# A change to a kernel

A Trainium2 kernel in raw Bass. Each change is traced through the code before it is run; then its result is given, and at the end why.

## The inputs

From the reference program:

~~~python
kernel_name = 'mk_conv_seq_d4_conv_nchw16_r4_045031'
~~~

The reference program's inputs, by name, type and shape:

~~~text
x: float32 [16, 16, 32, 32]
L0_conv_pn_g: float32 [1024]
L0_conv_pn_b: float32 [1024]
L0_conv_Wqk_p: float32 [1024, 2048]
L0_conv_Wv_p: float32 [1024, 1024]
L0_conv_conv_p_w: float32 [128, 1, 3, 3]
L0_conv_conv_p_b: float32 [128]
L0_conv_Wout_p: float32 [1024, 1024]
L0_conv_pln_g: float32 [1024]
L0_conv_pln_b: float32 [1024]
L0_conv_Wqk_w: float32 [1024, 2048]
L0_conv_wn_g: float32 [16384]
L0_conv_wn_b: float32 [16384]
L0_conv_Wv_w: float32 [16384, 1024]
L0_conv_conv_w_w: float32 [128, 1, 3, 3]
L0_conv_conv_w_b: float32 [128]
L0_conv_Wout_w: float32 [1024, 16384]
L1_conv_w1: float32 [16, 16, 3, 3]
L1_conv_b1: float32 [16]
L1_conv_w2: float32 [16, 16, 3, 3]
L1_conv_b2: float32 [16]
L2_conv_w1: float32 [16, 16, 3, 3]
L2_conv_b1: float32 [16]
L2_conv_w2: float32 [16, 16, 3, 3]
L2_conv_b2: float32 [16]
L3_conv_alpha_param: float32 []
L3_conv_beta_param: float32 []
~~~

## The kernel

This version passes the check below. Parts that the changes do not touch are left out, as marked.

~~~python
from contextlib import ExitStack
import concourse.bass as bass
from concourse import mybir
F32 = mybir.dt.float32
ALU = mybir.AluOpType
ACT = mybir.ActivationFunctionType
AX = mybir.AxisListType
P = 128
B, C, S = 16, 16, 32
HEADS = 8
PS = 8
PPW = S // PS
TOK = B * PPW * PPW
PD = PS * PS * C
WD = S * S * C
DH = PD // HEADS
KC = PD // P
TT = TOK // P
NBLK = TT * HEADS
BL = B // TT
G = 4
RG = S // G
WP = S + 2
ROWF = WP * B
ROW = S * B
NSLOT = 4
SLOTF = KC * 1024
HALFF = SLOTF // 2
PREFIX = ["q", "V0", "V1", "V2", "V3", "V4", "k", "V5", "V6", "V7", "v", "wq", "V8", "V9", "wk", "V10", "o",
          "V11", "V12", "V13", "V14", "V15"]
NV = WD // P // KC
NO = WD // 1024
STEPS = 10
NCH = 4
CC = C // NCH
EARLY = 24
SLOTS = STEPS * NCH
LN_EPS, D_EPS, DT = 1e-5, 1e-6, 0.01
LN2 = 0.6931471805599453
NCONV = 4
WS = 2
EDGES = (0, 6, 12, 18, 24, 28, 32)
SLOTS_OF = tuple(e // WS for e in EDGES[1:])
WAVES = len(SLOTS_OF)
NPIECE = 4
QUAD = 32
def columns(w, layer):
    return (0 if w == 0 else EDGES[w] - 1 - layer), (S if w == WAVES - 1 else EDGES[w + 1] - 1 - layer)
CONV_INSIDE = {3: (0, 0), 4: (0, 1), 5: (0, 2), 6: (1, 0), 7: (1, 1), 8: (1, 2), 9: (2, 0), 10: (2, 1), 11: (2, 2),
               12: (3, 0), 13: (3, 2), 14: (4, 1), 15: (4, 3)}
CONV_AHEAD = {14: (4, 0)}
CONV_AFTER = {5: [(0, 3)], 8: [(1, 3)], 11: [(2, 3)], 12: [(3, 1)], 13: [(3, 3)], 14: [(4, 2)],
              15: [(5, layer) for layer in range(NCONV)]}
CONV_ORDER = [c for s_ in range(NO) for c in [d[s_] for d in (CONV_AHEAD, CONV_INSIDE) if s_ in d] + CONV_AFTER.get(s_, [])]
assert CONV_ORDER == [(w, layer) for w in range(WAVES) for layer in range(NCONV)]
def halo_rows(eng, copy, shifts, w, layer, source, waits, halo_sem):
    a_, b_ = columns(w, layer)
    src, halo = source
    at = slice(a_ * B, b_ * B)
    cols = lambda part, g0, g1, dw: src[part, g0:g1, a_ + dw:b_ + dw, :].rearrange("p g w b -> p g (w b)")
    for semaphore, count in waits:
        eng.wait_ge(semaphore, count)
    for dw in shifts:
        copy(halo[dw * QUAD:(dw + 1) * QUAD, 1:G, at], cols(slice(P - QUAD, P), 0, G - 1, dw)).then_inc(halo_sem, 1)
    for n, dw in enumerate(shifts):
        eng.wait_ge(halo_sem, (w * NCONV + layer) * 2 * len(shifts) + n + 1)
        copy(halo[dw * QUAD:dw * QUAD + C, 0:G - 1, at], cols(slice(0, C), 1, G, dw)).then_inc(halo_sem, 1)
def parts(x):
    return [(2, S)] if x < NCH - 1 else [(2, S // 2 + 1), (S // 2 + 1, S)]
def early_columns(half):
    return (EARLY, S) if half else (0, EARLY)
def conv_done(w, layer):
    return w * NCONV // 2 + layer // 2 + 1
PARAMS = [("pn_g", KC), ("pn_b", KC), ("pln_g", KC), ("pln_b", KC), ("wn_g", P), ("wn_b", P),
# ... lines 75 to 79 left out
    _at += _w
NPARAM = _at
UX = ((1, "SV"), (-1, "-SV"))
UY = ((0, "2DV"), (1, "DV"), (-1, "DV"))
UXY = ((2, "DS"), (1, "2DS"), (-1, "-2DS"), (-2, "-DS"))
UYY = ((0, "6DD"), (1, "4DD"), (-1, "4DD"), (2, "DD"), (-2, "DD"))
UXX = ((0, "-2SS"), (2, "SS"), (-2, "SS"))
MATS = ["SV", "-SV", "DV", "2DV", "SS", "-2SS", "DS", "2DS", "-2DS", "-DS", "DD", "4DD", "6DD"]
NF = (S - 2) * B
EDGE_BANK = (3, 4, 0, 1)
MIXED, OUTER, STEP = 2, 3, 7
ONE, MINUS_TWO, ALPHA, BETA = range(2 * len(MATS), 2 * len(MATS) + 4)
NVM = (BETA + 1) * S
TURNS = NCH - 1
SEL = 2 * S - RG
class Slot:
    def __init__(self, k):
        self.k, self.q, self.live = k, k % 2, 1 <= k <= SLOTS
        self.i, self.c = (k - 1) // NCH, (k - 1) % NCH
        self.first = self.i == 0
def build(nc, x_patch, x_window, x_conv, params, wqk_p, wv_p, wout_p, wqk_w, wv_w, wout_w,
          conv_band, conv_halo, vmats, edge, select, image, out):
    with ExitStack() as ctx:
        def sb(name, cols):
            return ctx.enter_context(nc.sbuf_tensor(name, [P, cols], F32))
        def sem(name):
            return ctx.enter_context(nc.semaphore(name))
# ... lines 107 to 119 left out
        bank = ctx.enter_context(nc.psum_tensor("bank", [P, 8, 512], F32))
        def par(name):
            a, b = COL[name]
            return prm[:, a:b]
# ... lines 124 to 140 left out
        at = [0]
        def sm(cols):
            at[0] += cols
            return small[:, at[0] - cols:at[0]]
# ... lines 145 to 153 left out
        dt_ab = sm(2)
        wft = sm(KC * 2 * B)
        ld_patch, ld_prm, ld_win, ld_img = sem("ld_patch"), sem("ld_prm"), sem("ld_win"), sem("ld_img")
        ld_half = [sem(f"ld_half{r}") for r in range(2 * NSLOT)]
        ld_band, ld_vm, ld_edge, ld_sel = sem("ld_band"), sem("ld_vm"), sem("ld_edge"), sem("ld_sel")
        pe = {n: sem("pe_" + n) for n in (
            "slot_used", "patch_mean", "patch_var", "win_mean", "pool", "win_var", "pl_mean", "pl_var", "qkv",
            "scores", "vt", "pt", "attn", "out", "ds", "conv", "fld1", "fld2", "fldxy", "step", "hn", "edge", "chunk")}
        ve = {n: sem("ve_" + n) for n in (
            "order", "consts", "patch_centred", "fl", "pool_sums", "win_sums", "win_centred", "win_sq_sums", "xw", "pl_sums",
            "pl_sq_sums", "pln", "negmax", "prob", "pf", "dsl", "stage", "conv", "bank_turn", "img",
            "clip1", "clipxy", "clip2", "slope", "outer", "khk", "khh", "u", "pad", "scales", "mats", "fin", "halo", "u_in", "band")}
        ac = {n: sem("ac_" + n) for n in (
            "order", "patch_sq", "patch_std", "fl", "win_sq", "win_std", "pl_std", "qkv", "vt", "exp", "pt", "rows",
            "wwk", "wv", "conv", "p2", "sqr", "sqxy", "lnw", "psq", "w15", "ln", "invk", "invh", "low", "high", "x3",
            "halo", "u_in")}
        po = {n: sem("po_" + n) for n in ("zero", "bandz", "padz", "cxy", "m", "num", "cross", "clip_k", "clip_h")}
        st_image, ld_u = sem("st_image"), [sem(f"ld_u{c}") for c in range(NCH)]
        ld_turn = [[sem(f"ld_turn{t}_{c}") for c in range(NCH)] for t in range(1, NCH)]
        ld_last, st_out = [sem(f"ld_last{n}") for n in range(NPIECE)], sem("st_out")
        block = ctx.enter_context(nc.Block())
        CB = (RG + 2) * C
        bands = reg_c[:, 0:3 * NCONV * CB].rearrange("p (m n) -> p m n", n=CB)
        hmats = xw[:, 0:2 * NCONV * P].rearrange("p (m n) -> p m n", n=P)
        NB, NH = 3 * NCONV * 3 * C, NCONV * C
# ... lines 179 to 181 left out
        def halo_source(layer):
            return (xa4, halo_of[0]) if layer % 2 == 0 else (xb4, halo_of[1])
        def halo_waits(w, layer):
            if layer == 0:
                return [(ve["stage"], SLOTS_OF[w]), (po["zero"], 4)]
            before = ve if layer % 2 == 0 else ac
            return [(before["conv"], conv_done(w, layer - 1))]
        la = [0]
        def arena(cols):
            la[0] += cols
            return ring[:, la[0] - cols:la[0]]
        u = [reg_a[:, x * ROWF:(x + 1) * ROWF] for x in range(3)] + [reg_g[:, 0:ROWF]]
        u3 = lambda c: u[c].rearrange("p (w b) -> p w b", b=B)
        x3 = arena(NCH * ROW).rearrange("p (x n) -> p x n", x=NCH)
        edge_m = arena(P)
        dual = lambda cols: [arena(cols) for _ in range(2)]
        vm, sel = arena(NVM), arena(C * SEL)
        turned = arena(TURNS * NCH * ROWF).rearrange("p (t c n) -> p t c n", t=TURNS, c=NCH)
        u_in = lambda c: u[c][:, B:(S + 1) * B]
        u_half = lambda c, half: u[c][:, B + early_columns(half)[0] * B:B + early_columns(half)[1] * B]
        f01, f34, mix = dual(2 * NF), dual(2 * NF), dual(NF)
        p2, cxy, cross, mxy, sqm, num, slope, lnw = (dual(NF) for _ in range(8))
        ab, den, inv_h, kh = dual(2 * NF), dual(2 * NF), dual(NF), dual(2 * NF)
        clip_k, clip_h, low = dual(NF), dual(NF), dual(NF)
        assert la[0] <= NSLOT * SLOTF
        def bank_set(q):
            return 5 - 5 * q
        def pair(q):
            return bank[:, bank_set(q):bank_set(q) + 2, 0:NF]
        def mat(n, quad):
            return vm[quad * QUAD:(quad + 1) * QUAD, n * S:(n + 1) * S]
        def half_ready(eng, k, h):
            eng.wait_ge(ld_half[2 * (k % NSLOT) + h], 16 * (k // NSLOT + 1))
        k1 = len(PREFIX)
        thin_kinds = [kind for kind in PREFIX if kind[0] in "Vw"]
        U_W = 2 * (max(thin_kinds.index("wq"), thin_kinds.index("wk")) + 1)
        U_V = 2 * len(thin_kinds)
        U_ALL = U_V + 2 * NO
        def released(k, h):
            kind = PREFIX[k] if k < k1 else None
            if kind in ("q", "k", "v"):
                return pe["qkv"], 4 * ("q", "k", "v").index(kind) + 2 * (h + 1)
            if kind == "o":
                return pe["out"], 2 * (h + 1)
            return pe["slot_used"], 2 * (thin_kinds.index(kind) if kind else len(thin_kinds) + k - k1) + h + 1
        @block.sync
        def _(sp):
# ... lines 229 to 257 left out
            sp.wait_ge(pe["slot_used"], U_ALL)
            sp.dma_start(vm[:, 0:ALPHA * S], vmats).then_inc(ld_vm, 16)
            sp.dma_start(sel, select).then_inc(ld_sel, 16)
            sp.dma_start(edge_m, edge).then_inc(ld_edge, 16)
# ... lines 262 to 269 left out
            def turn(c):
                for t in range(1, NCH):
                    cut_ = QUAD * t
                    sp.dma_start(turned[cut_:P, t - 1, c, :], u[c][0:P - cut_, :]).then_inc(ld_turn[t - 1][c], 16)
                    sp.dma_start(turned[0:cut_, t - 1, c, :], u[c][P - cut_:P, :]).then_inc(ld_turn[t - 1][c], 16)
# ... lines 275 to 289 left out
        def _(te):
            def all_sum(dst, src, ready, value, signal):
                te.wait_ge(ready, value)
                te.matmul(dst, ones[:, :], src, start=True, stop=True).then_inc(pe[signal], 1)
# ... lines 294 to 324 left out
            def v_slot(s):
                k = PREFIX.index(f"V{s}")
                thin(k, lambda c: xw[:, (s * KC + c) * B:(s * KC + c) * B + 2 * B], 7, 0, s == 0, False)
            def keep_busy(times):
                for _ in range(times):
                    te.matmul(bank[:, 6, :], ones[:, :], prm[:, 0:512], start=True, stop=True)
# ... lines 331 to 346 left out
            def w_slot(kind):
                te.wait_ge(ve["pln"], 1)
                thin(PREFIX.index(kind), lambda c: pln[:, c * 2 * B:(c + 1) * 2 * B], 6, 256 * ("wq", "wk").index(kind), True, True)
# ... lines 350 to 422 left out
            def conv(w, layer):
# ... lines 424 to 437 left out
                for dw in range(3):
                    te.matmul(out_(0, G), bands[:, layer * 3 + dw, C:C + P], src[:, :, a_ + dw:b_ + dw, :],
                              start=(dw == 0), stop=False, skip_group_check=True)
                te.wait_ge(ac["halo"], 2 * (w * NCONV + layer + 1))
                te.wait_ge(ve["halo"], 4 * (w * NCONV + layer + 1))
                te.matmul(out_(0, G - 1), hmats[0:6 * C, layer, :], halo[0:6 * C, 0:G - 1, a_ * B:b_ * B],
                          start=False, stop=True, skip_group_check=True)
                te.matmul(out_(G - 1, G), hmats[0:6 * C, layer + NCONV, :], halo[0:6 * C, G - 1, a_ * B:b_ * B],
                          start=False, stop=True, skip_group_check=True).then_inc(pe["conv"], 1)
            for s_ in range(NO):
                i, m = s_ // NSLOT, s_ % NSLOT
                te.wait_ge(ve["bank_turn"], s_ + 1)
                if s_ == SLOTS_OF[0]:
                    te.wait_ge(ve["band"], 2 * G + 3)
                if s_ in CONV_AHEAD:
                    conv(*CONV_AHEAD[s_])
# ... lines 454 to 466 left out
            def stencil(field, a, t, terms, n):
                off, m = terms[n]
                m = MATS.index(m) + (0 if a.first else len(MATS))
                whole = (u[a.c] if t == 0 else turned[:, t - 1, a.c, :]).rearrange("p (w b) -> p w b", b=B)
                for j in range(NCH):
                    at_ = slice(QUAD * ((j + t) % NCH), QUAD * ((j + t) % NCH + 1))
                    last = te.matmul(bank[QUAD * j:QUAD * (j + 1), field, 0:NF], mat(m, (j + t) % NCH), whole[at_, 2 + off:S + off, :],
                                     start=(n == 0), stop=(n == len(terms) - 1), skip_group_check=True)
                return last
            def add(to, m, from_, start, stop):
                for j in range(NCH):
                    at_ = slice(QUAD * j, QUAD * (j + 1))
                    last = te.matmul(bank[at_, to, 0:NF], mat(m, j), from_[at_, :], start=start, stop=stop, skip_group_check=True)
                return last
            def slot_step(k):
                now, old, older = Slot(k), Slot(k - 1), Slot(k - 2)
                if old.live:
                    te.wait_ge(ld_turn[2][old.c], 32 * (old.i + 1))
                    if old.k > 1:
                        te.wait_ge(ve["clip2"], old.k - 1)
                    stencil(OUTER + 1, old, 3, UYY, 0)
                    stencil(MIXED, old, 2, UXY, 2)
                    if old.k > 1:
                        te.wait_ge(ve["clip2"], old.k - 1)
                    stencil(OUTER, old, 1, UXX, 0)
                    stencil(MIXED, old, 2, UXY, 3).then_inc(pe["fldxy"], 1)
                if older.live:
                    te.wait_ge(ve["outer"], older.k)
                    add(bank_set(older.q) + 1, ONE, ab[older.q][:, 0:NF], True, False)
                if old.live:
                    stencil(OUTER + 1, old, 3, UYY, 1)
                if older.live:
                    add(bank_set(older.q) + 1, ONE, ab[older.q][:, NF:2 * NF], False, False)
                if old.live:
                    stencil(OUTER + 1, old, 3, UYY, 2)
                    stencil(OUTER, old, 1, UXX, 1)
                if older.live:
                    te.wait_ge(po["cross"], older.k)
                    add(bank_set(older.q) + 1, MINUS_TWO, cross[older.q], False, True).then_inc(pe["hn"], 1)
                if old.live:
                    stencil(OUTER + 1, old, 3, UYY, 3)
                if now.live:
                    te.wait_ge(ld_turn[1][now.c], 32 * (now.i + 1))
                    if now.k > 1:
                        te.wait_ge(ve["clipxy"], now.k - 1)
                    stencil(MIXED, now, 2, UXY, 0)
                if old.live:
                    stencil(OUTER, old, 1, UXX, 2)
                    stencil(OUTER + 1, old, 3, UYY, 4).then_inc(pe["fld2"], 1)
                if now.live:
                    stencil(MIXED, now, 2, UXY, 1)
                    te.wait_ge(ld_turn[0][now.c], 32 * (now.i + 1))
                    if now.k > 2:
                        te.wait_ge(ve["khk"], now.k - 2)
                    stencil(bank_set(now.q), now, 1, UY, 0)
                if older.live:
                    te.wait_ge(po["clip_k"], older.k)
                    if older.k > 1:
                        te.wait_ge(ve["u"], older.k - 1)
                    add(STEP, ALPHA, clip_k[older.q], True, False)
                if now.live:
                    if now.k > 2:
                        te.wait_ge(ve["khh"], now.k - 2)
                    elif now.k == 2:
                        te.wait_ge(ac["u_in"], 2)
                    stencil(bank_set(now.q) + 1, now, 2, UX, 0)
                    stencil(bank_set(now.q), now, 1, UY, 1)
                if older.live:
                    te.wait_ge(po["clip_h"], older.k)
                    add(STEP, BETA, clip_h[older.q], False, True).then_inc(pe["step"], 1)
                if now.live:
                    stencil(bank_set(now.q) + 1, now, 2, UX, 1)
                    stencil(bank_set(now.q), now, 1, UY, 2).then_inc(pe["fld1"], 1)
            te.wait_ge(ld_vm, 16)
            te.wait_ge(ve["mats"], 2)
            for k in range(1, SLOTS + 2):
                slot_step(k)
            te.wait_ge(ld_edge, 16)
            for x in range(NCH):
                if x == NCH - 1:
                    slot_step(SLOTS + 2)
                if x < 2:
                    te.wait_ge(ve["clip2"], SLOTS)
                else:
                    te.wait_ge(ve["khk"], SLOTS - 1)
                    te.wait_ge(ve["khh"], SLOTS - 1)
                te.wait_ge(ve["u"], SLOTS - NCH + x + 1)
                for n, (a_, b_) in enumerate(parts(x)):
                    te.matmul(bank[:, EDGE_BANK[x] + n, 0:(b_ - a_) * B], edge_m, u[x][:, a_ * B:b_ * B],
                              start=True, stop=True).then_inc(pe["edge"], 1)
        @block.vector
        def _(v):
            n_order = [0]
            def then(ins):
                n_order[0] += 1
                ins.then_inc(ve["order"], 1)
                v.wait_ge(ve["order"], n_order[0])
            def kb(row, k):
                return row.unsqueeze(1).to_broadcast([P, k, row.shape[1]])
# ... lines 566 to 704 left out
            for n in range(2):
                taps = band_of[n].rearrange("p (m n) -> p m n", n=3 * C)
                for j in range(G):
                    q0, r = j * QUAD, 2 * j + n
                    o = bands[q0:q0 + QUAD, :, r * C:(r + 3) * C]
                    if n:
                        v.wait_ge(ve["band"], j + 1)
                        v.tensor_tensor(o, o, taps[q0:q0 + QUAD], ALU.add).then_inc(ve["band"], 1)
                    else:
                        v.tensor_copy(o, taps[q0:q0 + QUAD]).then_inc(ve["band"], 1)
            v.wait_ge(ac["wv"], 1)
            wv_s, w0, t1, t2 = (reg_b[:, 256 * n:256 * n + 256] for n in range(4))
# ... lines 717 to 725 left out
            v.tensor_tensor(wft, t1, t2, ALU.add).then_inc(ve["bank_turn"], NSLOT)
            v.wait_ge(po["bandz"], 2)
            for o, which in ((hmats[0:6 * C, 0:NCONV, P - C:P], "even"), (hmats[0:6 * C, 0:NCONV, 0:C], "odd"),
                             (hmats[0:6 * C, NCONV:, 0:C], "odd")):
                v.tensor_scalar(o, halo_in, par(which)[0:6 * C], None, ALU.mult).then_inc(ve["band"], 1)
            def conv(w, layer):
                a_, b_ = columns(w, layer)
                v.wait_ge(pe["conv"], w * NCONV + layer + 1)
                xv = xa4[:, :, 1 + a_:1 + b_, :]
                v.scalar_tensor_tensor(
                    xv, bank[:, layer % 2, 0:G * (b_ - a_) * B].rearrange("p (g w b) -> p g w b", g=G, b=B),
                    par("conv_b")[:, layer:layer + 1], xv, ALU.add, ALU.add).then_inc(ve["conv"], 1)
            for n in ("alpha", "beta"):
                then(v.scalar_tensor_tensor(par(n), par(n), -1.0, par(n), ALU.mult, ALU.max))
            v.tensor_scalar(dt_ab, prm[:, COL["alpha"][0]:COL["beta"][1]], DT, None, ALU.mult).then_inc(ve["scales"], 1)
            def halo_and_conv(w, layer):
                halo_rows(v, v.tensor_copy, (1, 2), w, layer, halo_source(layer), halo_waits(w, layer), ve["halo"])
                if layer % 2:
                    conv(w, layer)
            for s_ in range(NO):
# ... lines 746 to 749 left out
                v.wait_ge(pe["slot_used"], U_V + 2 * (s_ + 1))
                tr = reg_b[:, 1024 + 256 * m:1024 + 256 * (m + 1)]
                v.transpose(tr, bank[:, 4 + m, 0:256]).then_inc(ve["bank_turn"], 1)
                v.wait_ge(ve["bank_turn"], s_ + NSLOT + 1)
                xv = xa4[:, :, 1 + WS * s_:1 + WS * (s_ + 1), :]
                got = tr.rearrange("p (g w b) -> p g w b", g=G, b=2 * B)[:, :, :, 0:B]
                v.tensor_tensor(xv, xv, got, ALU.add).then_inc(ve["stage"], 1)
                for w, layer in CONV_AFTER.get(s_, ()):
                    halo_and_conv(w, layer)
            def slot_step(k):
                now, old, older = Slot(k), Slot(k - 1), Slot(k - 2)
                two = lambda a_: a_.rearrange("p (x n) -> p x n", x=2)
                if old.live:
                    v.wait_ge(ac["p2"], old.k)
                    v.wait_ge(ac["sqr"], old.k)
                    v.scalar_tensor_tensor(slope[old.q], pair(old.q)[:, 1, :], 1.0, p2[old.q], ALU.add, ALU.add).then_inc(ve["slope"], 1)
                    v.wait_ge(pe["fld2"], old.k)
                    v.tensor_scalar(two(f34[old.q]), bank[:, OUTER:OUTER + 2, 0:NF], 10.0, -10.0, ALU.min, ALU.max).then_inc(ve["clip2"], 1)
                    v.wait_ge(ve["clip2"], old.k)
                    v.scalar_tensor_tensor(two(ab[old.q]), pair(old.q), 1.0, two(f34[old.q]), ALU.add, ALU.mult).then_inc(ve["outer"], 1)
                if now.live:
                    v.wait_ge(pe["fld1"], now.k)
                    v.tensor_scalar(two(f01[now.q]), pair(now.q), 10.0, -10.0, ALU.min, ALU.max).then_inc(ve["clip1"], 1)
                    v.wait_ge(pe["fldxy"], now.k)
                    v.tensor_scalar(mix[now.q], bank[:, MIXED, 0:NF], 10.0, -10.0, ALU.min, ALU.max).then_inc(ve["clipxy"], 1)
                if older.live:
                    v.wait_ge(ac["high"], older.k)
                    if older.first:
                        v.wait_ge(ac["x3"], older.k)
                    inner = u[older.c][:, 2 * B:S * B]
                    v.scalar_tensor_tensor(inner, bank[:, STEP, 0:NF], DT, inner, ALU.subtract, ALU.add).then_inc(ve["u"], 1)
                if old.live:
                    v.wait_ge(po["num"], old.k)
                    v.wait_ge(ac["invk"], old.k)
                    v.tensor_tensor(kh[old.q][:, 0:NF], num[old.q], pair(old.q)[:, 0, :], ALU.mult).then_inc(ve["khk"], 1)
                if older.live:
                    if older.k <= SLOTS - NCH:
                        v.wait_ge(ve["u"], older.k)
                        image_ = u3(older.c)
                        v.tensor_copy(image_[:, 1:S + 1:S - 1, :], image_[:, 2:S:S - 3, :]).then_inc(ve["pad"], 1)
                if old.live:
                    v.wait_ge(pe["hn"], old.k)
                    v.wait_ge(ac["invh"], old.k)
                    v.tensor_tensor(kh[old.q][:, NF:2 * NF], pair(old.q)[:, 1, :], inv_h[old.q], ALU.mult).then_inc(ve["khh"], 1)
            v.wait_ge(ld_vm, 16)
            for n, m in enumerate((ALPHA, BETA)):
                v.tensor_scalar(vm[:, m * S:(m + 1) * S], vm[:, ONE * S:(ONE + 1) * S], dt_ab[:, n:n + 1], None, ALU.mult).then_inc(ve["mats"], 1)
            v.wait_ge(po["padz"], 2)
            for x in range(1, NCH, 2):
                v.wait_ge(pe["chunk"], x + 1)
                v.tensor_copy(u_half(x, 1), bank[:, 4 + x, 0:(S - EARLY) * B]).then_inc(ve["u_in"], 1)
            v.wait_ge(ve["scales"], 1)
            def finish(x):
                v.wait_ge(ac["x3"], x + 1)
                x3c = x3[:, x, :].rearrange("p (w b) -> p w b", b=B)
                for n, (a_, b_) in enumerate(parts(x)):
                    v.wait_ge(pe["edge"], x + n + 1)
                    got = bank[:, EDGE_BANK[x] + n, 0:(b_ - a_) * B].rearrange("p (w b) -> p w b", b=B)
                    inner = x3c[:, a_ - 1:b_ - 1, :]
                    v.scalar_tensor_tensor(inner, got, 0.7, inner, ALU.mult, ALU.add).then_inc(ve["fin"], 1)
                    w0, w1 = (0 if a_ == 2 else S - 1), (S if b_ == S else 1)
                    step, from_ = max(w1 - w0 - 1, 1), (b_ - a_ - 1 if a_ > 2 else 0)
                    rim = x3c[:, w0:w1:step, :]
                    v.scalar_tensor_tensor(rim, got[:, from_::max(b_ - a_ - 1, 1), :] if w1 - w0 > 1 else got[:, from_:from_ + 1, :], 0.7,
                                           rim, ALU.mult, ALU.add).then_inc(ve["fin"], 1)
            for k in range(1, SLOTS + 2):
                slot_step(k)
            for x in range(NCH - 1):
                finish(x)
            slot_step(SLOTS + 2)
            finish(NCH - 1)
        @block.scalar
        def _(a):
            a.dma_start(prm[:, :], params).then_inc(ld_prm, 16)
            nc.scalar.preload_act_table_set("sqrt_and_others")
            a.wait_ge(ve["consts"], 1)
            for h in range(2):
                at_h = slice(h * KC * TOK // 2, (h + 1) * KC * TOK // 2)
                a.wait_ge(ve["patch_centred"], h + 1)
                a.activation(reg_b[:, at_h], reg_a[:, at_h], ACT.Square).then_inc(ac["patch_sq"], 1)
            a.wait_ge(pe["patch_var"], 1)
            a.activation(rstd_p, bank[:, 1, 0:TOK], ACT.Sqrt, bias=eps_ln, scale=1.0 / PD).then_inc(ac["patch_std"], 1)
            a.wait_ge(ld_prm, 16)
            for c in range(KC):
                a.wait_ge(ve["fl"], c + 1)
                a.activation(fl[:, c, :], fl[:, c, :], ACT.Identity, bias=par("pn_b")[:, c:c + 1]).then_inc(ac["fl"], 1)
            a.wait_ge(ve["win_centred"], 1)
            a.activation(reg_g[:, :], xw[:, 0:P * B], ACT.Square).then_inc(ac["win_sq"], 1)
            for n in range(4):
                if n == 1:
                    a.wait_ge(pe["pl_var"], 1)
                    a.activation(pl_rstd, bank[:, 1, 0:B], ACT.Sqrt, bias=eps_ln, scale=1.0 / PD).then_inc(ac["pl_std"], 1)
                if n == 2:
                    a.wait_ge(pe["win_var"], 1)
                    a.activation(wrstd, bank[:, 2, 0:B], ACT.Sqrt, bias=eps_ln, scale=1.0 / WD).then_inc(ac["win_std"], 1)
                a.wait_ge(pe["qkv"], n + 1)
                a.activation(reg_c[:, n * 512:(n + 1) * 512], bank[:, 4 + n % 2, :], ACT.Copy).then_inc(ac["qkv"], 1)
            a.wait_ge(po["zero"], 1)
            a.dma_start(xa4[:, :, 1:S + 1, :], x_conv.rearrange("p (g w b) -> p g w b", g=G, b=B)).then_inc(ld_img, 16)
            for n in range(4):
# ... lines 850 to 878 left out
            for w, layer in CONV_ORDER:
                a_, b_ = columns(w, layer)
                halo_rows(a, lambda o, i: a.activation(o, i, ACT.Copy), (0,), w, layer, halo_source(layer),
                          halo_waits(w, layer), ac["halo"])
                if layer % 2:
                    continue
                a.wait_ge(pe["conv"], w * NCONV + layer + 1)
                a.activation(xb4[:, :, 1 + a_:1 + b_, :],
                             bank[:, layer % 2, 0:G * (b_ - a_) * B].rearrange("p (g w b) -> p g w b", g=G, b=B),
                             ACT.Relu, bias=par("conv_b")[:, layer:layer + 1]).then_inc(ac["conv"], 1)
            def slot_step(k):
                now, old, older = Slot(k), Slot(k - 1), Slot(k - 2)
                if old.live:
                    a.wait_ge(ve["clip1"], old.k)
                    a.activation(pair(old.q), f01[old.q].rearrange("p (x n) -> p x n", x=2), ACT.Square).then_inc(ac["sqr"], 1)
                    a.wait_ge(ve["clipxy"], old.k)
                    a.activation(sqm[old.q], mix[old.q], ACT.Square).then_inc(ac["sqxy"], 1)
                    a.wait_ge(ve["slope"], old.k)
                    a.activation(lnw[old.q], slope[old.q], ACT.Ln, bias=D_EPS).then_inc(ac["lnw"], 1)
                    a.wait_ge(ve["slope"], old.k)
                    a.activation(den[old.q][:, 0:NF], slope[old.q], ACT.Square).then_inc(ac["psq"], 1)
                    a.wait_ge(ac["lnw"], old.k)
                    a.activation(den[old.q][:, NF:2 * NF], lnw[old.q], ACT.Exp, bias=LN2, scale=1.5).then_inc(ac["w15"], 1)
                if older.live:
                    a.wait_ge(pe["step"], older.k)
                    a.activation(low[older.q], bank[:, STEP, 0:NF], ACT.Relu, bias=DT, scale=-1.0).then_inc(ac["low"], 1)
                if old.live:
                    a.wait_ge(ac["psq"], old.k)
                    a.wait_ge(ac["w15"], old.k)
                    a.activation(den[old.q], den[old.q], ACT.Ln, bias=D_EPS).then_inc(ac["ln"], 1)
                if older.live:
                    a.wait_ge(ac["low"], older.k)
                    a.activation(bank[:, STEP, 0:NF], low[older.q], ACT.Relu, bias=2 * DT, scale=-1.0).then_inc(ac["high"], 1)
                if now.live:
                    a.wait_ge(ve["clip1"], now.k)
                    a.activation(p2[now.q], f01[now.q][:, 0:NF], ACT.Square).then_inc(ac["p2"], 1)
                if old.live:
                    a.wait_ge(ve["outer"], old.k)
                    a.wait_ge(ac["ln"], old.k)
                    a.activation(pair(old.q)[:, 0, :], den[old.q][:, 0:NF], ACT.Exp, scale=-1.0).then_inc(ac["invk"], 1)
                    a.wait_ge(ac["ln"], old.k)
                    a.activation(inv_h[old.q], den[old.q][:, NF:2 * NF], ACT.Exp, scale=-1.0).then_inc(ac["invh"], 1)
            a.wait_ge(po["padz"], 2)
            for x in range(0, NCH, 2):
                a.wait_ge(pe["chunk"], x + 1)
                a.activation(u_half(x, 1), bank[:, 4 + x, 0:(S - EARLY) * B], ACT.Copy).then_inc(ac["u_in"], 1)
            for x in range(NCH):
                a.wait_ge(ld_u[x], 16)
                a.wait_ge((ve if x % 2 else ac)["u_in"], x // 2 + 1)
                a.activation(x3[:, x, :], u_in(x), ACT.Copy, scale=0.3).then_inc(ac["x3"], 1)
            for k in range(1, SLOTS + 3):
                slot_step(k)
        @block.gpsimd
        def _(p):
            p.memset(xa[:, :], 0.0).then_inc(po["zero"], 1)
            p.wait_ge(pe["scores"], 4)
            p.memset(reg_d[:, :], 0.0).then_inc(po["zero"], 1)
            p.wait_ge(ve["img"], TT)
            p.memset(bands, 0.0).then_inc(po["bandz"], 1)
            p.wait_ge(po["bandz"], 1)
            p.dma_start(band_in, conv_band).then_inc(ld_band, 16)
            p.dma_start(reg_g[0:6 * C, NB:NB + NH], conv_halo).then_inc(ld_band, 16)
            p.wait_ge(pe["slot_used"], U_V)
            p.memset(hmats, 0.0).then_inc(po["bandz"], 1)
            p.memset(reg_e[:, :], 0.0).then_inc(po["zero"], 1)
            p.wait_ge(ve["pf"], 4)
            p.memset(reg_f[:, :], 0.0).then_inc(po["zero"], 1)
            p.memset(reg_a[:, :], 0.0).then_inc(po["padz"], 1)
            p.wait_ge(ve["band"], 2 * G + 3)
            p.memset(reg_g[:, :], 0.0).then_inc(po["padz"], 1)
            def slot_step(k):
                now, old = Slot(k), Slot(k - 1)
                if old.live:
                    p.wait_ge(ve["clipxy"], old.k)
                    p.wait_ge(po["cxy"], old.k)
                    p.tensor_tensor(cross[old.q], cxy[old.q], mix[old.q], ALU.mult).then_inc(po["cross"], 1)
                    p.wait_ge(ve["clip2"], old.k)
                    p.tensor_tensor(mxy[old.q], f34[old.q][:, 0:NF], f34[old.q][:, NF:2 * NF], ALU.mult).then_inc(po["m"], 1)
                    p.wait_ge(ac["sqxy"], old.k)
                    p.wait_ge(po["m"], old.k)
                    p.tensor_tensor(num[old.q], mxy[old.q], sqm[old.q], ALU.subtract).then_inc(po["num"], 1)
                if now.live:
                    p.wait_ge(ve["clip1"], now.k)
                    p.tensor_tensor(cxy[now.q], f01[now.q][:, 0:NF], f01[now.q][:, NF:2 * NF], ALU.mult).then_inc(po["cxy"], 1)
                if old.live:
                    p.wait_ge(ve["khk"], old.k)
                    p.tensor_scalar(clip_k[old.q], kh[old.q][:, 0:NF], 5.0, -5.0, ALU.min, ALU.max).then_inc(po["clip_k"], 1)
                    p.wait_ge(ve["khh"], old.k)
                    p.tensor_scalar(clip_h[old.q], kh[old.q][:, NF:2 * NF], 5.0, -5.0, ALU.min, ALU.max).then_inc(po["clip_h"], 1)
            for k in range(1, SLOTS + 2):
                slot_step(k)
    return nc
def vertical_operators(np):
    sv = np.eye(S) * 2 + np.eye(S, k=1) + np.eye(S, k=-1)
    dv = np.eye(S, k=1) - np.eye(S, k=-1)
    edge = np.eye(S)
    edge[0], edge[S - 1] = edge[1], edge[S - 2]
    ops = {"SV": sv / 8, "DV": dv / 8, "SS": sv @ sv / 64, "DS": dv @ sv / 64, "DD": dv @ dv / 64}
    def op(name):
        factor = name[:-2]
        return {"": 1, "-": -1}.get(factor) or int(factor), ops[name[-2:]]
    mats = [(op(n)[0] * op(n)[1]).T for n in MATS] + [(op(n)[0] * op(n)[1] @ edge).T for n in MATS] + [np.eye(S), -2 * np.eye(S)]
    return (np.tile(np.concatenate(mats, 1), (NCH, 1)).astype(np.float32), np.kron(np.eye(CC), edge.T).astype(np.float32))
def kernel(**inputs):
# ... lines 983 to 1003 left out
    d["conv_band"] = np.tile(conv_w[:, :, :, ::-1, :].transpose(2, 0, 4, 3, 1).reshape(C, 3 * NCONV * 3 * C), (RG, 1))
# ... lines 1005 to 1008 left out
    cols = {
# ... lines 1010 to 1015 left out
        "conv_b": np.tile(conv_b.T, (RG, 1)),
# ... lines 1017 to 1029 left out
    for n in ("x_patch", "x_window", "x_conv", "params", "wqk_p", "wv_p", "wout_p", "wqk_w", "wv_w", "wout_w",
# ... lines 1031 to 1033 left out
        args.append(nc.dram_tensor(n, arrays[n].shape, F32, kind="ExternalInput").ap())
    args.append(nc.dram_tensor("image", (C * S, EARLY * B), F32).ap())
    args.append(nc.dram_tensor("out", (NCH * P, ROW), F32, kind="ExternalOutput").ap())
# ... lines 1037 to 1041 left out
~~~

## The check

Each version is built for the chip and then run in the instruction-level simulator with its race detector on. The run must end, and the outputs must be finite and agree with the reference within bounds. A version can fail by a data race, a semaphore race, a deadlock, NaN or inf, wrong values, a read of memory that it has not written, or a refusal by the build. The simulator fills memory that was never written with NaN and refuses most reads of bytes that still belong to an earlier tile.

## Change 1, to the kernel above

~~~diff
--- before.py
+++ after.py
@@ -86,7 +86,8 @@
 UXX = ((0, "-2SS"), (2, "SS"), (-2, "SS"))
 MATS = ["SV", "-SV", "DV", "2DV", "SS", "-2SS", "DS", "2DS", "-2DS", "-DS", "DD", "4DD", "6DD"]
 NF = (S - 2) * B
-EDGE_BANK = (3, 4, 0, 1)
+EDGE_BANK = (2, 0, 1, 3)
+LAST_HN, LAST_STEP = (6, 2), (7, 5)
 MIXED, OUTER, STEP = 2, 3, 7
 ONE, MINUS_TWO, ALPHA, BETA = range(2 * len(MATS), 2 * len(MATS) + 4)
 NVM = (BETA + 1) * S
@@ -162,7 +163,7 @@
         ve = {n: sem("ve_" + n) for n in (
             "order", "consts", "patch_centred", "fl", "pool_sums", "win_sums", "win_centred", "win_sq_sums", "xw", "pl_sums",
             "pl_sq_sums", "pln", "negmax", "prob", "pf", "dsl", "stage", "conv", "bank_turn", "img",
-            "clip1", "clipxy", "clip2", "slope", "outer", "khk", "khh", "u", "pad", "scales", "mats", "fin", "halo", "u_in", "band")}
+            "clip1", "clipxy", "clip2", "slope", "outer", "khk", "khh", "u", "pad", "scales", "mats", "fin", "shift", "halo", "u_in", "band")}
         ac = {n: sem("ac_" + n) for n in (
             "order", "patch_sq", "patch_std", "fl", "win_sq", "win_std", "pl_std", "qkv", "vt", "exp", "pt", "rows",
             "wwk", "wv", "conv", "p2", "sqr", "sqxy", "lnw", "psq", "w15", "ln", "invk", "invh", "low", "high", "x3",
@@ -204,6 +205,7 @@
         ab, den, inv_h, kh = dual(2 * NF), dual(2 * NF), dual(NF), dual(2 * NF)
         clip_k, clip_h, low = dual(NF), dual(NF), dual(NF)
         assert la[0] <= NSLOT * SLOTF
+        halves = (slice(0, NF // 2), slice(NF // 2, NF))
         def bank_set(q):
             return 5 - 5 * q
         def pair(q):
@@ -473,11 +475,14 @@
                     last = te.matmul(bank[QUAD * j:QUAD * (j + 1), field, 0:NF], mat(m, (j + t) % NCH), whole[at_, 2 + off:S + off, :],
                                      start=(n == 0), stop=(n == len(terms) - 1), skip_group_check=True)
                 return last
-            def add(to, m, from_, start, stop):
+            def add(to, m, from_, start, stop, cols=slice(0, NF)):
                 for j in range(NCH):
                     at_ = slice(QUAD * j, QUAD * (j + 1))
-                    last = te.matmul(bank[at_, to, 0:NF], mat(m, j), from_[at_, :], start=start, stop=stop, skip_group_check=True)
+                    last = te.matmul(bank[at_, to, cols], mat(m, j), from_[at_, cols], start=start, stop=stop, skip_group_check=True)
                 return last
+            def edge_of(x):
+                te.wait_ge(ve["u"], SLOTS - NCH + x + 1)
+                te.matmul(bank[:, EDGE_BANK[x], 0:NF], edge_m, u[x][:, 2 * B:S * B], start=True, stop=True).then_inc(pe["edge"], 1)
             def slot_step(k):
                 now, old, older = Slot(k), Slot(k - 1), Slot(k - 2)
                 if old.live:
@@ -519,6 +524,10 @@
                     if now.k > 2:
                         te.wait_ge(ve["khk"], now.k - 2)
                     stencil(bank_set(now.q), now, 1, UY, 0)
+                if old.k == SLOTS:
+                    te.wait_ge(ld_edge, 16)
+                    te.wait_ge(ve["clipxy"], SLOTS)
+                    edge_of(0)
                 if older.live:
                     te.wait_ge(po["clip_k"], older.k)
                     if older.k > 1:
@@ -541,19 +550,36 @@
             te.wait_ge(ve["mats"], 2)
             for k in range(1, SLOTS + 2):
                 slot_step(k)
-            te.wait_ge(ld_edge, 16)
-            for x in range(NCH):
-                if x == NCH - 1:
-                    slot_step(SLOTS + 2)
-                if x < 2:
-                    te.wait_ge(ve["clip2"], SLOTS)
-                else:
-                    te.wait_ge(ve["khk"], SLOTS - 1)
-                    te.wait_ge(ve["khh"], SLOTS - 1)
-                te.wait_ge(ve["u"], SLOTS - NCH + x + 1)
-                for n, (a_, b_) in enumerate(parts(x)):
-                    te.matmul(bank[:, EDGE_BANK[x] + n, 0:(b_ - a_) * B], edge_m, u[x][:, a_ * B:b_ * B],
-                              start=True, stop=True).then_inc(pe["edge"], 1)
+            last = Slot(SLOTS)
+            te.wait_ge(ve["khk"], SLOTS - 1)
+            edge_of(1)
+            te.wait_ge(ve["clip2"], SLOTS)
+            for n, cols in enumerate(halves):
+                te.matmul(bank[:, EDGE_BANK[last.c] + n, 0:NF // 2], edge_m, u[last.c][:, 2 * B:S * B][:, cols],
+                          start=True, stop=False, skip_group_check=True)
+            te.wait_ge(ve["outer"], SLOTS)
+            for n, cols in enumerate(halves):
+                if n == 1:
+                    te.wait_ge(ve["fin"], 2)
+                add(LAST_HN[n], ONE, ab[last.q][:, 0:NF], True, False, cols)
+                add(LAST_HN[n], ONE, ab[last.q][:, NF:2 * NF], False, False, cols)
+                if n == 0:
+                    te.wait_ge(po["cross"], SLOTS)
+                add(LAST_HN[n], MINUS_TWO, cross[last.q], False, True, cols).then_inc(pe["hn"], 1)
+            te.wait_ge(po["clip_k"], SLOTS)
+            te.wait_ge(ve["u"], SLOTS - 1)
+            for n, cols in enumerate(halves):
+                if n == 1:
+                    te.wait_ge(ve["khk"], SLOTS)
+                add(LAST_STEP[n], ALPHA, clip_k[last.q], True, False, cols)
+                te.wait_ge(po["clip_h"], SLOTS + n)
+                add(LAST_STEP[n], BETA, clip_h[last.q], False, True, cols).then_inc(pe["step"], 1)
+            te.wait_ge(ve["khh"], SLOTS - 1)
+            edge_of(2)
+            for n, cols in enumerate(halves):
+                te.wait_ge(ac["high"], SLOTS + n)
+                te.matmul(bank[:, EDGE_BANK[last.c] + n, 0:NF // 2], edge_m, slope[last.q][:, cols],
+                          start=False, stop=True, skip_group_check=True).then_inc(pe["edge"], 1)
         @block.vector
         def _(v):
             n_order = [0]
@@ -756,49 +782,6 @@
                 v.tensor_tensor(xv, xv, got, ALU.add).then_inc(ve["stage"], 1)
                 for w, layer in CONV_AFTER.get(s_, ()):
                     halo_and_conv(w, layer)
-            def slot_step(k):
-                now, old, older = Slot(k), Slot(k - 1), Slot(k - 2)
-                two = lambda a_: a_.rearrange("p (x n) -> p x n", x=2)
-                if old.live:
-                    v.wait_ge(ac["p2"], old.k)
-                    v.wait_ge(ac["sqr"], old.k)
-                    v.scalar_tensor_tensor(slope[old.q], pair(old.q)[:, 1, :], 1.0, p2[old.q], ALU.add, ALU.add).then_inc(ve["slope"], 1)
-                    v.wait_ge(pe["fld2"], old.k)
-                    v.tensor_scalar(two(f34[old.q]), bank[:, OUTER:OUTER + 2, 0:NF], 10.0, -10.0, ALU.min, ALU.max).then_inc(ve["clip2"], 1)
-                    v.wait_ge(ve["clip2"], old.k)
-                    v.scalar_tensor_tensor(two(ab[old.q]), pair(old.q), 1.0, two(f34[old.q]), ALU.add, ALU.mult).then_inc(ve["outer"], 1)
-                if now.live:
-                    v.wait_ge(pe["fld1"], now.k)
-                    v.tensor_scalar(two(f01[now.q]), pair(now.q), 10.0, -10.0, ALU.min, ALU.max).then_inc(ve["clip1"], 1)
-                    v.wait_ge(pe["fldxy"], now.k)
-                    v.tensor_scalar(mix[now.q], bank[:, MIXED, 0:NF], 10.0, -10.0, ALU.min, ALU.max).then_inc(ve["clipxy"], 1)
-                if older.live:
-                    v.wait_ge(ac["high"], older.k)
-                    if older.first:
-                        v.wait_ge(ac["x3"], older.k)
-                    inner = u[older.c][:, 2 * B:S * B]
-                    v.scalar_tensor_tensor(inner, bank[:, STEP, 0:NF], DT, inner, ALU.subtract, ALU.add).then_inc(ve["u"], 1)
-                if old.live:
-                    v.wait_ge(po["num"], old.k)
-                    v.wait_ge(ac["invk"], old.k)
-                    v.tensor_tensor(kh[old.q][:, 0:NF], num[old.q], pair(old.q)[:, 0, :], ALU.mult).then_inc(ve["khk"], 1)
-                if older.live:
-                    if older.k <= SLOTS - NCH:
-                        v.wait_ge(ve["u"], older.k)
-                        image_ = u3(older.c)
-                        v.tensor_copy(image_[:, 1:S + 1:S - 1, :], image_[:, 2:S:S - 3, :]).then_inc(ve["pad"], 1)
-                if old.live:
-                    v.wait_ge(pe["hn"], old.k)
-                    v.wait_ge(ac["invh"], old.k)
-                    v.tensor_tensor(kh[old.q][:, NF:2 * NF], pair(old.q)[:, 1, :], inv_h[old.q], ALU.mult).then_inc(ve["khh"], 1)
-            v.wait_ge(ld_vm, 16)
-            for n, m in enumerate((ALPHA, BETA)):
-                v.tensor_scalar(vm[:, m * S:(m + 1) * S], vm[:, ONE * S:(ONE + 1) * S], dt_ab[:, n:n + 1], None, ALU.mult).then_inc(ve["mats"], 1)
-            v.wait_ge(po["padz"], 2)
-            for x in range(1, NCH, 2):
-                v.wait_ge(pe["chunk"], x + 1)
-                v.tensor_copy(u_half(x, 1), bank[:, 4 + x, 0:(S - EARLY) * B]).then_inc(ve["u_in"], 1)
-            v.wait_ge(ve["scales"], 1)
             def finish(x):
                 v.wait_ge(ac["x3"], x + 1)
                 x3c = x3[:, x, :].rearrange("p (w b) -> p w b", b=B)
@@ -812,11 +795,63 @@
                     rim = x3c[:, w0:w1:step, :]
                     v.scalar_tensor_tensor(rim, got[:, from_::max(b_ - a_ - 1, 1), :] if w1 - w0 > 1 else got[:, from_:from_ + 1, :], 0.7,
                                            rim, ALU.mult, ALU.add).then_inc(ve["fin"], 1)
+            def slot_step(k):
+                now, old, older = Slot(k), Slot(k - 1), Slot(k - 2)
+                two = lambda a_: a_.rearrange("p (x n) -> p x n", x=2)
+                if old.live:
+                    v.wait_ge(ac["p2"], old.k)
+                    v.wait_ge(ac["sqr"], old.k)
+                    v.scalar_tensor_tensor(slope[old.q], pair(old.q)[:, 1, :], 1.0, p2[old.q], ALU.add, ALU.add).then_inc(ve["slope"], 1)
+                    v.wait_ge(pe["fld2"], old.k)
+                    v.tensor_scalar(two(f34[old.q]), bank[:, OUTER:OUTER + 2, 0:NF], 10.0, -10.0, ALU.min, ALU.max).then_inc(ve["clip2"], 1)
+                    v.wait_ge(ve["clip2"], old.k)
+                    v.scalar_tensor_tensor(two(ab[old.q]), pair(old.q), 1.0, two(f34[old.q]), ALU.add, ALU.mult).then_inc(ve["outer"], 1)
+                    if old.k == SLOTS:
+                        finish(0)
+                if now.live:
+                    v.wait_ge(pe["fld1"], now.k)
+                    v.tensor_scalar(two(f01[now.q]), pair(now.q), 10.0, -10.0, ALU.min, ALU.max).then_inc(ve["clip1"], 1)
+                    v.wait_ge(pe["fldxy"], now.k)
+                    v.tensor_scalar(mix[now.q], bank[:, MIXED, 0:NF], 10.0, -10.0, ALU.min, ALU.max).then_inc(ve["clipxy"], 1)
+                if older.live:
+                    v.wait_ge(ac["high"], older.k)
+                    if older.first:
+                        v.wait_ge(ac["x3"], older.k)
+                    inner = u[older.c][:, 2 * B:S * B]
+                    v.scalar_tensor_tensor(inner, bank[:, STEP, 0:NF], DT, inner, ALU.subtract, ALU.add).then_inc(ve["u"], 1)
+                if old.live:
+                    v.wait_ge(po["num"], old.k)
+                    v.wait_ge(ac["invk"], old.k)
+                    v.tensor_tensor(kh[old.q][:, 0:NF], num[old.q], pair(old.q)[:, 0, :], ALU.mult).then_inc(ve["khk"], 1)
+                if older.live:
+                    if older.k <= SLOTS - NCH:
+                        v.wait_ge(ve["u"], older.k)
+                        image_ = u3(older.c)
+                        v.tensor_copy(image_[:, 1:S + 1:S - 1, :], image_[:, 2:S:S - 3, :]).then_inc(ve["pad"], 1)
+                if old.live and old.k < SLOTS:
+                    v.wait_ge(pe["hn"], old.k)
+                    v.wait_ge(ac["invh"], old.k)
+                    v.tensor_tensor(kh[old.q][:, NF:2 * NF], pair(old.q)[:, 1, :], inv_h[old.q], ALU.mult).then_inc(ve["khh"], 1)
+                elif old.live:
+                    v.wait_ge(ac["invh"], SLOTS)
+                    for n, cols in enumerate(halves):
+                        v.wait_ge(pe["hn"], SLOTS + n)
+                        v.tensor_tensor(kh[old.q][:, NF:2 * NF][:, cols], bank[:, LAST_HN[n], cols], inv_h[old.q][:, cols], ALU.mult).then_inc(ve["khh"], 1)
+                        if n == 0:
+                            finish(1)
+            v.wait_ge(ld_vm, 16)
+            for n, m in enumerate((ALPHA, BETA)):
+                v.tensor_scalar(vm[:, m * S:(m + 1) * S], vm[:, ONE * S:(ONE + 1) * S], dt_ab[:, n:n + 1], None, ALU.mult).then_inc(ve["mats"], 1)
+            v.wait_ge(po["padz"], 2)
+            for x in range(1, NCH, 2):
+                v.wait_ge(pe["chunk"], x + 1)
+                v.tensor_copy(u_half(x, 1), bank[:, 4 + x, 0:(S - EARLY) * B]).then_inc(ve["u_in"], 1)
+            v.wait_ge(ve["scales"], 1)
             for k in range(1, SLOTS + 2):
                 slot_step(k)
-            for x in range(NCH - 1):
-                finish(x)
-            slot_step(SLOTS + 2)
+            v.tensor_scalar(x3[:, NCH - 1, :], x3[:, NCH - 1, :], -0.7 * DT, None, ALU.add).then_inc(ve["shift"], 1)
+            finish(2)
+            v.wait_ge(ve["shift"], 1)
             finish(NCH - 1)
         @block.scalar
         def _(a):
@@ -926,8 +961,14 @@
                 a.wait_ge(ld_u[x], 16)
                 a.wait_ge((ve if x % 2 else ac)["u_in"], x // 2 + 1)
                 a.activation(x3[:, x, :], u_in(x), ACT.Copy, scale=0.3).then_inc(ac["x3"], 1)
-            for k in range(1, SLOTS + 3):
+            for k in range(1, SLOTS + 2):
                 slot_step(k)
+            last = Slot(SLOTS)
+            for n, cols in enumerate(halves):
+                a.wait_ge(pe["step"], SLOTS + n)
+                a.activation(low[last.q][:, cols], bank[:, LAST_STEP[n], cols], ACT.Relu, bias=DT, scale=-1.0).then_inc(ac["low"], 1)
+                a.wait_ge(ac["low"], SLOTS + n)
+                a.activation(slope[last.q][:, cols], low[last.q][:, cols], ACT.Relu, bias=2 * DT, scale=-1.0).then_inc(ac["high"], 1)
         @block.gpsimd
         def _(p):
             p.memset(xa[:, :], 0.0).then_inc(po["zero"], 1)
@@ -963,8 +1004,13 @@
                 if old.live:
                     p.wait_ge(ve["khk"], old.k)
                     p.tensor_scalar(clip_k[old.q], kh[old.q][:, 0:NF], 5.0, -5.0, ALU.min, ALU.max).then_inc(po["clip_k"], 1)
-                    p.wait_ge(ve["khh"], old.k)
-                    p.tensor_scalar(clip_h[old.q], kh[old.q][:, NF:2 * NF], 5.0, -5.0, ALU.min, ALU.max).then_inc(po["clip_h"], 1)
+                    if old.k < SLOTS:
+                        p.wait_ge(ve["khh"], old.k)
+                        p.tensor_scalar(clip_h[old.q], kh[old.q][:, NF:2 * NF], 5.0, -5.0, ALU.min, ALU.max).then_inc(po["clip_h"], 1)
+                    else:
+                        for n, cols in enumerate(halves):
+                            p.wait_ge(ve["khh"], SLOTS + n)
+                            p.tensor_scalar(clip_h[old.q][:, cols], kh[old.q][:, NF:2 * NF][:, cols], 5.0, -5.0, ALU.min, ALU.max).then_inc(po["clip_h"], 1)
             for k in range(1, SLOTS + 2):
                 slot_step(k)
     return nc
~~~

### Trace

1. Hunks in order.
- `EDGE_BANK` becomes (2, 0, 1, 3); `LAST_HN` = (6, 2), `LAST_STEP` = (7, 5).
- New semaphore `ve["shift"]`; `halves` = columns 0:240 and 240:480 (NF = 480).
- TensorE: `add` takes `cols`; new `edge_of(x)`; `edge_of(0)` inside `slot_step(41)`; new tail replacing `slot_step(42)`.
- VectorE: `finish(0)` and `finish(1)` move into `slot_step(41)`; last `khh` op split in two; `x3[:, 3]` shifted by -0.7*DT; `slot_step(42)` removed.
- ScalarE: `slot_step(42)` removed; last low/high pair split, high written into `slope[last.q]`.
- GpSimd: last `clip_h` split in two.

2. Numbers. SLOTS = 40. Slot 40 has q = 0, c = 3, bank set 5 and 6. Slot 39 has q = 1, c = 2, bank set 0 and 1. `ve["u"]` now ends at 39; the largest printed wait is `edge_of(2)` with 40-4+2+1 = 39, met. Counts hn, step, khh, clip_h, low, high end at 41, and the waits are `SLOTS + n` = 40, 41. `pe["edge"]`: edge_of(0) 1, edge_of(1) 2, edge_of(2) 3, halves 4 and 5; `finish` waits `x + n + 1` = 1, 2, 3, 4, 5. These agree. `ve["fin"]` still reaches 2, 4, 6, 10 in the same order; the store waits in the sync block are left out.

3. Does any wait form a cycle? TensorE in step 41: `edge_of(0)` needs clipxy 40, issued by VectorE in its step 40 after `pe["fldxy"]` 40. The old block of TensorE step 41 increments fldxy for old.k = 40, before `edge_of(0)`. VectorE step 40 then continues; u 37 comes from VectorE step 39. VectorE step 41: `finish(0)` needs edge 1, which needs nothing later on VectorE. `ve["u"]` 39 needs high 39, step 39, TensorE step 41, clip_h 39 from khh 39 in VectorE step 40, which needs hn 39 from TensorE step 41, issued before `edge_of(0)`. TensorE tail: khk 39, u 38, clip2 40, outer 40, cross 40 (first GpSimd op of step 41), fin 2, all precede VectorE's wait for hn 40. `finish(1)` needs edge 2, issued early. clip_k 40 needs khk 40, which needs only num 40, invk 40. clip_h 40, 41 follow khh 40, 41. No cycle appears.

4. Bank 2. `edge_of(0)` overwrites MIXED after `te.wait_ge(ve["clipxy"], SLOTS)`, the last reader. `LAST_HN[1]` = 2 is written after `te.wait_ge(ve["fin"], 2)`, both reads of `finish(0)` complete. The khh read waits on hn 41. Ordered.

5. Banks 0 and 1. `edge_of(1)` writes bank 0 after khk 39, the VectorE read of `pair(1)[:, 0, :]`; that read waited on invk 39, the ScalarE write, and invk 39 waited on outer 39. `edge_of(2)` writes bank 1 after khh 39. Both closed by those two waits.

6. Banks 3 and 4. The first edge matmuls follow `te.wait_ge(ve["clip2"], SLOTS)`, the last read of OUTER. Each has `start=True` in its own bank, and nothing else starts a group there before the accumulating matmuls. `u[3]` was last written by u 36, implied by the u 38 wait in `edge_of(1)`. Shapes [128, 240] match `parts(3)` = (2,17), (17,32), 15*16 = 240 columns.

7. Bank 6. The first `add(6, ...)` follows outer 40, the last VectorE read of `pair(0)`; the ScalarE square write (sqr 40) precedes slope 40, earlier on VectorE. Slope 40 itself read bank 6 before clip2 40 and outer 40 on the strict FIFO queue. Of `pair(0)`, ScalarE then writes bank 5 only (invk). The three adds use columns 0:240 per quadrant, first one with start, a complete group before the next.

8. Banks 7 and 5. `add(7, ALPHA, ...)` follows `te.wait_ge(ve["u"], SLOTS - 1)`, the last read of STEP for slot 39. Bank 5 is written after khk 40, which read the invk values. ScalarE reads wait step 40 and 41. Closed.

9. `slope[0]` is now overwritten by ScalarE for high 40 and 41. Earlier readers are the lnw and psq activations on ScalarE. `a.wait_ge(ac["psq"], old.k)` and the lnw wait in step 41 already had ScalarE wait for their completion. The VectorE write of slope 40 was waited on too. TensorE reads after `ac["high"]`. `low[0]` was last read by high 38; step 40 comes after TensorE waited u 39, which follows u 38 and its wait on high 38. Closed through that chain.

10. The added shift: `v.tensor_scalar(x3[:, NCH - 1, :], x3[:, NCH - 1, :], -0.7 * DT, None, ALU.add)`. Who writes `x3[:, 3]`, and is VectorE ordered after it? ScalarE writes it with x3 count 4. VectorE waited `ac["x3"]` at `older.first` for older.k = 1..4, so count 4 was observed in step 6. Closed. Neighbours on VectorE: the previous instruction writes `kh`, the next (`finish(2)`) touches `x3[:, 2]`; `finish(3)` waits `ve["shift"]` 1 for the same-engine read-after-write.

11. Values. Previously u += high - DT, then x3 += 0.7 * edge_m^T u. Now x3 += 0.7 * (E u + E high) - 0.7*DT. This is equal when E maps a constant to itself. `edge_m` = kron(eye(CC), edge.T), and out = edge_m.T @ u = edge @ u per block; every row of `edge` holds a single one, so a constant passes unchanged. The rim columns 0 and 31 take `got` columns as well and also receive the shift, since it covers all 512 columns. Columns covered by `finish(3)`: inner 1:16 and 16:31, rims 0 and 31, all 32. Consistent, differing only by rounding.

12. `finish(0)` earlier: `x3[:, 0]` written long before, wait `ac["x3"]` 1 kept. `u[0]` final at u 37 (slot 37, c = 0), `u[1]` at 38, `u[2]` at 39; the waits 37, 38, 39 match. Same-engine neighbours in the split khh ops: half 0 writes `kh[0][:, 480:720]`, earlier read by clip_h 38 on GpSimd; VectorE u 38 followed high 38, step 38, clip_h 38. `clip_h[0]` was read by step 38 matmuls, covered through khh 40 after u 38. `finish(1)` reads bank 0 while TensorE writes banks 2, 7, 5; no shared bank. `finish(2)` reads bank 1 while TensorE writes 3 and 4.

13. Removed blocks. TensorE step 42 carried waits on outer, cross, clip_k, u, clip_h; all reappear in the tail. The `ld_edge` wait moved ahead of the first use of `edge_m`. Operands stay legal: GpSimd touches SBUF only, each VectorE op takes one PSUM input, matmul outputs fit a bank.

14. Weighing. No certain fault was found. The riskiest new access is the TensorE write of bank 2 for `LAST_HN[1]` after `finish(0)` reads it, closed by `te.wait_ge(ve["fin"], 2)`; next is the ScalarE overwrite of `slope[0]`, closed by the psq and lnw waits. The sync block waits are left out and carry the remaining risk. The forecast is a pass.

Verdict before the run: it passes the check (chance of passing: 80 in 100).

### Result

The version passed the check.

## Why change 1 passed

A near version failed with a data race:

~~~text
PsumBankConflict: PSUM bank conflict (core 0): DVE READ(bank) and the earlier PE WRITE(bank) both use PSUM bank 6, partitions 0-31, and nothing orders them: the earlier instruction is PE instruction #5080 and engine DVE is only synchronized with PE instructions through #5071.
Prior Instruction I-6137 :  PE Matmult out=[dt.float32@bank_set+3312:[[4096, 32], [1, 240]]] in=[dt.float32@ring_set+17520:[[32768, 32], [1, 240]], dt.float32@ring_set+3040:[[32768, 32], [1, 32]]] start_tensor_calc=False stop_tensor_calc=True tile_size=(32, 32) tile_position=(0, 0) 
[cut]
~~~

From that version to this one (the hunks that bear on the fault; one other is left out):

~~~diff
--- before.py
+++ after.py
@@ -88,4 +88,5 @@
 NF = (S - 2) * B
 EDGE_BANK = (2, 0, 1, 3)
+LAST_HN, LAST_STEP = (6, 2), (7, 5)
 MIXED, OUTER, STEP = 2, 3, 7
 ONE, MINUS_TWO, ALPHA, BETA = range(2 * len(MATS), 2 * len(MATS) + 4)
@@ -559,15 +560,19 @@
             te.wait_ge(ve["outer"], SLOTS)
             for n, cols in enumerate(halves):
-                add(bank_set(last.q) + 1, ONE, ab[last.q][:, 0:NF], True, False, cols)
-                add(bank_set(last.q) + 1, ONE, ab[last.q][:, NF:2 * NF], False, False, cols)
+                if n == 1:
+                    te.wait_ge(ve["fin"], 2)
+                add(LAST_HN[n], ONE, ab[last.q][:, 0:NF], True, False, cols)
+                add(LAST_HN[n], ONE, ab[last.q][:, NF:2 * NF], False, False, cols)
                 if n == 0:
                     te.wait_ge(po["cross"], SLOTS)
-                add(bank_set(last.q) + 1, MINUS_TWO, cross[last.q], False, True, cols).then_inc(pe["hn"], 1)
+                add(LAST_HN[n], MINUS_TWO, cross[last.q], False, True, cols).then_inc(pe["hn"], 1)
             te.wait_ge(po["clip_k"], SLOTS)
             te.wait_ge(ve["u"], SLOTS - 1)
             for n, cols in enumerate(halves):
-                add(STEP, ALPHA, clip_k[last.q], True, False, cols)
+                if n == 1:
+                    te.wait_ge(ve["khk"], SLOTS)
+                add(LAST_STEP[n], ALPHA, clip_k[last.q], True, False, cols)
                 te.wait_ge(po["clip_h"], SLOTS + n)
-                add(STEP, BETA, clip_h[last.q], False, True, cols).then_inc(pe["step"], 1)
+                add(LAST_STEP[n], BETA, clip_h[last.q], False, True, cols).then_inc(pe["step"], 1)
             te.wait_ge(ve["khh"], SLOTS - 1)
             edge_of(2)
@@ -832,5 +837,5 @@
                     for n, cols in enumerate(halves):
                         v.wait_ge(pe["hn"], SLOTS + n)
-                        v.tensor_tensor(kh[old.q][:, NF:2 * NF][:, cols], pair(old.q)[:, 1, cols], inv_h[old.q][:, cols], ALU.mult).then_inc(ve["khh"], 1)
+                        v.tensor_tensor(kh[old.q][:, NF:2 * NF][:, cols], bank[:, LAST_HN[n], cols], inv_h[old.q][:, cols], ALU.mult).then_inc(ve["khh"], 1)
                         if n == 0:
                             finish(1)
~~~

The weakest place is the split of the last slot into `halves`. TensorE writes the second half while VectorE or ScalarE reads the first. The Trainium skill, PSUM — Partial Sum Buffer, states the rule: two engines on one bank and quadrant collide even at disjoint columns, so guarding goes by bank, not by address.

`LAST_HN, LAST_STEP = (6, 2), (7, 5)` gives each half its own bank. The borrowed banks are freed by `te.wait_ge(ve["fin"], 2)` (both reads of `finish(0)` in bank 2) and `te.wait_ge(ve["khk"], SLOTS)` (the last read of bank 5).

The near version wrote both halves to `bank_set(last.q) + 1`, bank 6. The message shows I-6137 at offset 3312 = 6*512 + 240, 240 columns, partitions 0-31, `stop_tensor_calc=True`: the first matmul of the `MINUS_TWO` add for half 1. Twelve matmuls make a half; #5071 ends half 0, and 5071 + 9 = 5080. The message names a DVE read of bank 6 ordered after TensorE only through #5071, and the reading instruction itself is cut. The one VectorE read of bank 6 between the waits for `pe["hn"]` 40 and 41 is `pair(old.q)[:, 1, cols]` for half 0. The near version also wrote both halves of the step to `STEP`, bank 7; its ScalarE read is not printed and no message shows a conflict there. On a chip the skill page gives an error status and wrong reads; not run.

The trace in hindsight. The forecast was right. Steps 4, 7 and 8 decided it: each half has its own bank, and the `fin` and `khk` waits free banks 2 and 5. The trace never stated why the halves need separate banks, and the last step ranked reuse of bank 2 first rather than that split. Step 7 is false in "outer 40, the last VectorE read of `pair(0)`": khk 40 reads `pair(old.q)[:, 0, :]`, bank 5, later; for bank 6 outer 40 is the last such read, so the conclusion stands. Step 6 is false in "`u[3]` was last written by u 36": the `ve["pad"]` copy for slot 36 writes columns 1 and 32 of `u3(3)` after it; the edge matmuls read columns 2 to 31 only, so that conclusion also holds. Steps 2 and 14 left the sync-block store waits open, and step 11 took `edge_m` from `vertical_operators` through left-out lines; the simulator pass settles both for the check.

To carry over. When a PSUM result is split into column halves so that a reader starts on the first while TensorE writes the second, check that the halves lie in different banks or quadrants. For each borrowed bank, find the wait on its last reader.
